# A change to a kernel

A Trainium2 kernel in raw Bass. Each change is traced through the code before it is run; then its result is given, and at the end why.

## The inputs

The reference program's inputs, by name, type and shape:

~~~text
x: float32 [128, 64, 128]
adj: int32 [128, 64, 64]
L0_gnn_W: float32 [128, 128]
L0_gnn_a_src: float32 [128]
L0_gnn_a_dst: float32 [128]
L0_ffn_Wr: float32 [128, 8]
L0_ffn_br: float32 [8]
L0_ffn_ln_g: float32 [8, 128]
L0_ffn_ln_b: float32 [8, 128]
L0_ffn_W1: float32 [8, 128, 512]
L0_ffn_b1: float32 [8, 512]
L0_ffn_W2: float32 [8, 512, 128]
L0_ffn_b2: float32 [8, 128]
L1_gnn_W: float32 [128, 128]
L1_gnn_a: float32 [256, 1]
L1_ffn_gate_w: float32 [128, 8]
L1_ffn_gate_b: float32 [8]
L1_ffn_W1: float32 [8, 128, 256]
L1_ffn_b1: float32 [8, 256]
L1_ffn_W2: float32 [8, 256, 128]
L1_ffn_b2: float32 [8, 128]
~~~

## The kernel

This version passes the check below. Parts that the changes do not touch are left out, as marked.

~~~python
from contextlib import ExitStack
import concourse.bass as bass
from concourse import mybir
ALU = mybir.AluOpType
ACT = mybir.ActivationFunctionType
AX_X = mybir.AxisListType.X
F32 = mybir.dt.float32
F16 = mybir.dt.float16
BF16 = mybir.dt.bfloat16
I32 = mybir.dt.int32
U32 = mybir.dt.uint32
P = 128
D = 128
NODES = 64
N_TOK = 128 * NODES
TILES = 8
BLK = TILES * P
NBLK = N_TOK // BLK
NE = 8
TOP = 2
GRP = 256
GT = GRP // P
NG = 72
CAP = N_TOK + GRP
SPARE = NG * GRP - N_TOK * TOP
ROWS = NE * CAP + SPARE
ROW_W = D + 2
NO_TOKEN = 4 * N_TOK
AHEAD = 4
TURNS = NG // AHEAD - 1
EPS = 1e-5
S_X, S_W, S_H = 1024.0, 64.0, 32.0
HID = [512, 256]
MASKED = [-1.0e9, -9.0e15]
BIG = 3.0e38
C_ID, C_TRI, C_REV, C_TOK, C_BASE, C_G, C_END = 0, 128, 256, 320, 328, 336, 336 + NG
class Chain:
    def __init__(self, eng, sem):
        self.eng, self.sem, self.base, self.k = eng, sem, 0, 0
    def did(self, ins):
        ins.then_inc(self.sem, 1)
        self.k += 1
    def wait(self):
        self.eng.wait_ge(self.sem, self.base + self.k)
    def loop(self, i, first, per):
        self.start = self.base + self.k
        self.base, self.k = self.start + (i - first) * per, 0
    def looped(self, turns, per):
        assert self.k == per, ("signals of a turn", self.k)
        self.base, self.k = self.start + turns * per, 0
def wait_past(eng, sem, value):
    if not (isinstance(value, int) and value <= 0):
        eng.wait_ge(sem, value)
class LayerSems:
    def __init__(self, sem, sems, L):
        self.x_in, self.x_done = sems(f"x_in{L}"), sems(f"x_done{L}")
        self.ve, self.rs = sems(f"ve{L}", 3), sems(f"rs{L}", 3)
        self.xn_ready, self.xT_ps, self.xT_sb = sem(f"xn_ready{L}"), sem(f"xT_ps{L}"), sem(f"xT_sb{L}")
        self.e_ps, self.e_copied, self.e_ready = sem(f"e_ps{L}"), sem(f"e_copied{L}"), sem(f"e_ready{L}")
        self.hs_ps, self.hs_sb = sem(f"hs_ps{L}"), sem(f"hs_sb{L}")
        self.E_sb, self.ET_ps, self.ET_sb = sem(f"E_sb{L}"), sem(f"ET_ps{L}"), sem(f"ET_sb{L}")
        self.att_ps, self.rinv_ready, self.hp_ready = sem(f"att_ps{L}"), sem(f"rinv_ready{L}"), sem(f"hp_ready{L}")
        self.xt_ready, self.xtT_ps, self.xtT_sb = sem(f"xt_ready{L}"), sem(f"xtT_ps{L}"), sem(f"xtT_sb{L}")
        self.lg_done, self.rx_ready, self.rexp = sem(f"lg_done{L}"), sem(f"rx_ready{L}"), sem(f"rexp{L}")
        self.hot_ready, self.rank_done = sem(f"hot_ready{L}"), sem(f"rank_done{L}")
        self.slots_ready, self.x1w_ready = sem(f"slots_ready{L}"), sem(f"x1w_ready{L}")
        self.scattered, self.stored = sems(f"scattered{L}"), sems(f"stored{L}")
        self.tables, self.pads_out = sem(f"tables{L}"), sem(f"pads_out{L}")
        self.g_loaded, self.y_out = sems(f"g_loaded{L}_", AHEAD), sems(f"y_out{L}_", AHEAD)
        self.gT_ps, self.gT_sb = sem(f"gT_ps{L}"), sem(f"gT_sb{L}")
        self.h_ps, self.act_done, self.h_split = sem(f"h_ps{L}"), sem(f"act_done{L}"), sem(f"h_split{L}")
        self.y_done, self.y_ready, self.dst_done = sem(f"y_done{L}"), sem(f"y_ready{L}"), sem(f"dst_done{L}")
DVE_SIGNALS = [86, 74]
ACT_CHAIN_BASE = [0, 3 * NBLK]
def gnn_moe_kernel(nc, x, adj, gW0, a_src, a_dst, Wr0, br0, ln_g, ln_b, W1_0, b1_0, W2_0, b2_0,
                   gW1, a_1, Wr1, br1, W1_1, b1_1, W2_1, b2_1, consts, out):
    NC = [h // P for h in HID]
    row_buf = [nc.dram_tensor(f"row_buf{L}", [ROWS, ROW_W], F32, kind="Internal").ap() for L in range(2)]
    x1_buf = [nc.dram_tensor(f"x1_buf{L}", [N_TOK, ROW_W], F32, kind="Internal").ap() for L in range(2)]
    y_buf = [nc.dram_tensor(f"y_buf{L}", [TOP * N_TOK, D], F32, kind="Internal").ap() for L in range(2)]
    Wr, br, b2 = [Wr0, Wr1], [br0, br1], [b2_0, b2_1]
    W1, W2 = [W1_0, W1_1], [W2_0, W2_1]
    with ExitStack() as ctx:
        def sb(name, shape, dt=F32):
            return ctx.enter_context(nc.sbuf_tensor(name, shape, dt))
        def sem(name):
            return ctx.enter_context(nc.semaphore(name))
        def sems(name, n=2):
            return [sem(f"{name}{k}") for k in range(n)]
        cst = sb("cst", [P, C_END])
        ident = cst[:, C_ID:C_ID + P]
        ident16 = sb("ident16", [P, P], F16)
        tri16 = sb("tri16", [P, P], BF16)
        ones16 = sb("ones16", [P, P], BF16)
# ... lines 95 to 147 left out
        cnt, ng_e, one8, cum = (sb(n, [P, NE]) for n in ("cnt", "ng_e", "one8", "cum"))
        cnt_i, end_i = sb("cnt_i", [P, NE], I32), sb("end_i", [P, NE], I32)
        past = sb("past", [P, NG, NE])
        past_n = sb("past_n", [P, NG, NE])
        grp_e, grp_b, grp_c, grp_r = (sb(n, [P, NG]) for n in ("grp_e", "grp_b", "grp_c", "grp_r"))
        grp_ei, grp_ri = sb("grp_ei", [P, NG], I32), sb("grp_ri", [P, NG], I32)
        g_in = [sb(f"g_in{k}", [P, GT, ROW_W]) for k in range(AHEAD)]
        g_xT = [sb(f"g_xT{q}", [P, 2, GRP], F16) for q in range(2)]
        g_act = [sb(f"g_act{q}", [P, 4, GRP]) for q in range(2)]
        g_h = [sb(f"g_h{q}", [P, 2, 4, GRP], F16) for q in range(2)]
        g_y = [sb(f"g_y{k}", [P, GT, D]) for k in range(AHEAD)]
        g_k = sb("g_k", [P, GT])
        g_dst = [sb(f"g_dst{k}", [P, GT], U32) for k in range(AHEAD)]
        bank = [ctx.enter_context(nc.psum_tensor(f"bank{k}", [P, 512], F32)) for k in range(8)]
        lg_ps = bank[7][:, 0:TILES * NE]
        rank_ps = bank[7][:, 64:64 + TILES * NE]
        tot_ps = bank[7][:, 128:128 + NE]
        sum_ps = bank[7][:, 384:384 + TILES]
        cst_in, vec_in, gw_in, rt_in = sem("cst_in"), sem("vec_in"), sem("gw_in"), sem("rt_in")
        stage_in, stage_used = sem("stage_in"), sem("stage_used")
        set_ready, vecT_ps, vec_ready, set_ps, set_sb, ttl_ps = (
            sem("set_ready"), sem("vecT_ps"), sem("vec_ready"), sem("set_ps"), sem("set_sb"), sem("ttl_ps"))
        dve_chain, act_chain = sem("dve_chain"), sem("act_chain")
        bw_ps, pool_turns = sem("bw_ps"), sem("pool_turns")
        spare_out = sem("spare_out")
        w_ready = sems("w_ready")
        out_st = sems("out_st")
        fin_done, fin_in = sem("fin_done"), sems("fin_in")
        SL = []
        for L in range(2):
            s = LayerSems(sem, sems, L)
            SL.append(s)
        block = ctx.enter_context(nc.Block())
        def table_values(eng, table, g, n, top):
            at = table[0:1, g:g + n] if isinstance(g, int) else table[0:1, bass.ds(g, n)]
            return nc.values_load_multi_w_load_instructions(at, engines=[eng], min_val=0, max_val=top)[1]
        per = 2
# ... lines 185 to 187 left out
        def _(sp):
# ... lines 189 to 197 left out
            def load(L, n, q):
                s = SL[L]
                if L == 0:
                    sp.dma_start(xin[q][:, :, 0:D], tok3(x, n)).then_inc(s.x_in[q], 16)
                else:
                    sp.dma_start(xin[q][:, :, :], tok3(x1_buf[0], n)).then_inc(s.x_in[q], 16)
                    for k in range(TOP):
                        sp.dma_start(yin[q][:, k, :, :], y_buf[0][bass.ds(n * BLK + k * N_TOK, BLK), :].rearrange(
                            "(t p) w -> p t w", p=P)).then_inc(s.x_in[q], 16)
                sp.dma_start(adj_in[q][:, :, :], tok3(adj, n)).then_inc(s.x_in[q], 16)
            def store(L, n, q):
                sp.wait_ge(SL[L].x1w_ready, n + 1)
                sp.dma_start(tok3(x1_buf[L], n), x1w[q][:, :, :]).then_inc(SL[L].stored[q], 16)
            def blocks(L):
# ... lines 212 to 224 left out
                def load_stage(m):
                    k = 2 * L + m
                    if k:
                        sp.wait_ge(stage_used, k)
                    src, width = stages[m]
                    sp.dma_start(w_stage[:, 0:width].rearrange("p (a b) -> p a b", a=src.shape[1]), src).then_inc(stage_in, 16)
# ... lines 231 to 240 left out
            def groups(L):
                s = SL[L]
                for q in range(2):
                    sp.wait_ge(s.scattered[q], 16 * TOP * TILES * NBLK // 2)
                sp.wait_ge(s.tables, 1)
                for e in range(NE):
                    end = sp.value_load(end_i[0:1, e:e + 1], min_val=0, max_val=NE * CAP - GRP)
                    sp.dma_start(row_buf[L][bass.ds(end, GRP), :].rearrange("(t p) w -> p t w", p=P),
                                 pad_row[:, :].unsqueeze(1).to_broadcast([P, GT, ROW_W])).then_inc(s.pads_out, 16)
                sp.wait_ge(s.pads_out, 16 * NE)
                if L == 0:
                    sp.wait_ge(spare_out, 32)
                def load_group(g, k):
                    r = sp.value_load(grp_ri[0:1, bass.ds(g, 1)], min_val=0, max_val=ROWS - GRP)
                    sp.dma_start(g_in[k][:, :, :], row_buf[L][bass.ds(r, GRP), :].rearrange("(t p) w -> p t w", p=P)
                                 ).then_inc(s.g_loaded[k], 16)
                for k in range(AHEAD):
                    load_group(k, k)
                with sp.Fori(0, TURNS) as i:
                    for k in range(AHEAD):
                        g = AHEAD * i + k
                        sp.wait_ge(s.gT_ps, g + 1)
                        sp.wait_ge(s.dst_done, g + 1)
                        load_group(g + AHEAD, k)
            def all_written(L):
                for k in range(AHEAD):
                    sp.wait_ge(SL[L].y_out[k], 16 * GT * NG // AHEAD)
                for q in range(2):
                    sp.wait_ge(SL[L].stored[q], 16 * NBLK // 2)
            blocks(0)
            groups(0)
            all_written(0)
# ... lines 273 to 275 left out
            def load_last(n, q):
                sp.dma_start(xin[q][:, :, :], tok3(x1_buf[1], n)).then_inc(fin_in[q], 16)
                for k in range(TOP):
                    sp.dma_start(yin[q][:, k, :, :], y_buf[1][bass.ds(n * BLK + k * N_TOK, BLK), :].rearrange(
                        "(t p) w -> p t w", p=P)).then_inc(fin_in[q], 16)
            def store_last(n, q):
                sp.wait_ge(fin_done, n + 1)
                sp.dma_start(tok3(out, n), xin[q][:, :, 0:D]).then_inc(out_st[q], 16)
            for n in range(2):
                load_last(n, n)
            with sp.Fori(0, NBLK // per - 1) as i:
                for q in range(2):
                    n = per * i + q
# ... lines 289 to 296 left out
        def _(pool):
            for L in range(2):
                s = SL[L]
                with pool.Fori(0, NBLK // per) as i:
                    for q in range(2):
                        pool.wait_ge(s.slots_ready, per * i + q + 1)
                        pool.sem_inc(pool_turns, 1)
                        for k in range(TOP):
                            for t in range(TILES):
                                pool.indirect_dma_start(
                                    row_buf[L][:, :], bass.IndirectOffsetOnAxis(ap=slot[q][:, k, t:t + 1], axis=0),
                                    pay[q][:, t, :], None).then_inc(s.scattered[q], 16)
                with pool.Fori(0, NG // AHEAD) as i:
                    for k in range(AHEAD):
                        pool.wait_ge(s.y_ready, AHEAD * i + k + 1)
                        pool.wait_ge(s.dst_done, AHEAD * i + k + 1)
                        pool.sem_inc(pool_turns, 1)
                        for t in range(GT):
                            pool.indirect_dma_start(
                                y_buf[L][:, :], bass.IndirectOffsetOnAxis(ap=g_dst[k][:, t:t + 1], axis=0),
                                g_y[k][:, t, :], None, bounds_check=TOP * N_TOK - 1, oob_is_err=False
                            ).then_inc(s.y_out[k], 16)
        @block.tensor
        def _(pe):
            pe.wait_ge(vec_in, 16 * 7)
            pe.wait_ge(cst_in, 16)
            nc.tensor.transpose(bank[0][:, 0:68], vec_rows[:, :], ident[0:68, 0:68]).then_inc(vecT_ps, 1)
            pe.wait_ge(gw_in, 32)
            for L in range(2):
                last = nc.tensor.transpose(bank[1][:, L * P:(L + 1) * P], gw[L][:, :], ident)
            last.then_inc(set_ps, 1)
            pe.wait_ge(vec_ready, 1)
            for k in range(4):
                lhsT = gw[0] if k < 2 else gwT[1]
                last = nc.tensor.matmul(bank[2][:, k * NODES:(k + 1) * NODES], lhsT[:, :], att_vec[:, k, :],
                                        start=True, stop=True)
            last.then_inc(ttl_ps, 1)
            pe.wait_ge(set_sb, 1)
            pe.wait_ge(rt_in, 16 * 6)
            def transpose_tiles(src):
                for t in range(TILES):
                    last = nc.tensor.transpose(bank[t // 4][:, (t % 4) * P:(t % 4 + 1) * P], src[:, t, :], ident)
                return last
            def block_step(L, n):
                s = SL[L]
                w_h = gwT[0] if L == 0 else gw[1]
                pe.wait_ge(s.xn_ready, n + 1)
                transpose_tiles(xn).then_inc(s.xT_ps, 1)
                pe.wait_ge(s.xT_sb, n + 1)
                halves = xnT[:, :, :].rearrange("p t (g j) -> p t g j", g=2)
                for g in range(2):
                    nc.tensor.matmul(bank[2][g * NODES:(g + 1) * NODES, :], to_score[:, 2 * L + 1, :], halves[:, :, g, :],
                                     start=True, stop=False, skip_group_check=True)
                for t in range(TILES):
                    last = nc.tensor.matmul(bank[2][:, t * NODES:(t + 1) * NODES], xnT[:, t, :], to_score[:, 2 * L, :],
                                            start=False, stop=(t == TILES - 1), skip_group_check=True)
                last.then_inc(s.e_ps, 1)
                for t in range(TILES):
                    last = nc.tensor.matmul(bank[3 + t // 4][:, (t % 4) * P:(t % 4 + 1) * P], xnT[:, t, :], w_h[:, :],
                                            start=True, stop=True)
                last.then_inc(s.hs_ps, 1)
                pe.wait_ge(s.E_sb, n + 1)
                transpose_tiles(pair_e).then_inc(s.ET_ps, 1)
                pe.wait_ge(s.hs_sb, n + 1)
                pe.wait_ge(s.ET_sb, n + 1)
                for t in range(TILES):
                    nc.tensor.matmul(bank[5 + t // 4][:, (t % 4) * P:(t % 4 + 1) * P], pair_eT[:, t, :], h_sb[:, t, :],
                                     start=True, stop=True)
                    last = nc.tensor.matmul(sum_ps[:, t:t + 1], pair_eT[:, t, :], ones[:, :], start=True, stop=True)
                last.then_inc(s.att_ps, 1)
                pe.wait_ge(s.xt_ready, n + 1)
                transpose_tiles(xn).then_inc(s.xtT_ps, 1)
                pe.wait_ge(s.xtT_sb, n + 1)
                for t in range(TILES):
                    last = nc.tensor.matmul(lg_ps[:, t * NE:(t + 1) * NE], xnT[:, t, :], wr[L][:, :], start=True, stop=True)
                last.then_inc(s.lg_done, 1)
                pe.wait_ge(s.hot_ready, n + 1)
                hot_v = hot_any[:, :, :].rearrange("p t e -> p (t e)")
                nc.tensor.matmul(rank_ps, tri16[:, :], hot_v, start=True, stop=False, skip_group_check=True)
                for d in range(1, TILES):
                    nc.tensor.matmul(rank_ps[:, d * NE:], ones16[:, :], hot_v[:, 0:(TILES - d) * NE],
                                     start=False, stop=(d == TILES - 1), skip_group_check=True)
                for t in range(TILES):
                    last = nc.tensor.matmul(tot_ps, ones16[:, :], hot_v[:, t * NE:(t + 1) * NE],
                                            start=(t == 0), stop=(t == TILES - 1), skip_group_check=True)
                last.then_inc(s.rank_done, 1)
            def groups(L):
                s = SL[L]
                x_ps = [bank[b][:, 0:GRP].bitcast(F16).rearrange("p (h n) -> p h n", h=2) for b in (4, 7)]
                def to_feature_rows(k, turn):
                    q, turn = k % 2, turn + k // AHEAD
                    pe.wait_ge(s.g_loaded[k % AHEAD], 16 * (turn + 1))
                    rows16 = g_in[k % AHEAD][:, :, :].bitcast(F16)
                    for hl in range(2):
                        for t in range(GT):
                            last = nc.tensor.transpose(x_ps[q][:, hl, t * P:(t + 1) * P],
                                                       rows16[:, t, hl * D:(hl + 1) * D], ident16[:, :])
                    last.then_inc(s.gT_ps, 1)
                def experts(g, n):
                    return table_values(mybir.EngineType.PE, grp_ei, g, n, NE - 1)
                def up(g, q, e):
                    pe.wait_ge(s.gT_sb, g + 1)
                    w = w1[L][:, :, :, :].rearrange("p e a h -> p (e a h)")
                    for c in range(NC[L]):
                        dst = bank[2 * q + c // 2][:, (c % 2) * GRP:(c % 2 + 1) * GRP]
                        for m, (wp, xp) in enumerate(((0, 0), (0, 1), (1, 0))):
                            last = nc.tensor.matmul(dst, w[:, bass.ds(e * (2 * HID[L]) + (wp * HID[L] + c * P), P)],
                                                    g_xT[q][:, xp, :], start=(m == 0), stop=(m == 2))
                        if c % 2:
                            last.then_inc(s.h_ps, 1)
                def down(g, q, e):
                    w = w2[L][:, :, :, :, :].rearrange("p e c a d -> p (e c a d)")
                    pe.wait_ge(s.h_split, (NC[L] // 2) * (g + 1))
                    for t in range(GT):
                        m = 0
                        for c in range(NC[L]):
                            for wp, hp in ((0, 0), (0, 1), (1, 0)):
                                last = nc.tensor.matmul(
                                    bank[5 + q][:, t * D:(t + 1) * D], g_h[q][:, hp, c, t * P:(t + 1) * P],
                                    w[:, bass.ds(e * (2 * HID[L]) + (2 * c + wp) * D, D)],
                                    start=(m == 0), stop=(m == 3 * NC[L] - 1))
                                m += 1
                    last.then_inc(s.y_done, 1)
                pe.wait_ge(s.tables, 1)
                pe.wait_ge(w_ready[L], 1)
                to_feature_rows(0, 0)
                to_feature_rows(1, 0)
                up(0, 0, experts(0, 1)[0])
                def step(g, k, turn, e, e_next):
                    if e_next is not None:
                        if not (turn is TURNS and k > 1):
                            to_feature_rows(k + 2, turn)
                        up(g + 1, (k + 1) % 2, e_next)
                    down(g, k % 2, e)
                with pe.Fori(0, TURNS) as i:
                    es = experts(AHEAD * i, AHEAD + 1)
                    for k in range(AHEAD):
                        step(AHEAD * i + k, k, i, es[k], es[k + 1])
                es = (*experts(NG - AHEAD, AHEAD), None)
                for k in range(AHEAD):
                    step(NG - AHEAD + k, k, TURNS, es[k], es[k + 1])
            for L in range(2):
                with pe.Fori(0, NBLK // per) as i:
                    for q in range(2):
                        block_step(L, per * i + q)
                if L == 0:
                    pe.wait_ge(stage_in, 16)
                    for e in range(NE):
                        for c in range(NC[0]):
                            k = e * NC[0] + c
                            last = nc.tensor.matmul(bank[0][:, k:k + 1], w_stage[:, e * HID[0] + c * P:e * HID[0] + (c + 1) * P],
                                                    vec_cols[:, V_B + e:V_B + e + 1], start=True, stop=True)
                    last.then_inc(bw_ps, 1)
                groups(L)
        @block.scalar
        def _(act):
            ch = Chain(act, act_chain)
            act.wait_ge(set_sb, 1)
            def copy_banks(b, dst):
                for k in range(2):
                    last = nc.scalar.activation(dst[:, 4 * k:4 * k + 4, :], bank[b + k][:, :].rearrange("p (t d) -> p t d", d=P),
                                                ACT.Copy)
                return last
            def rsqrt_guess(s, k, n):
                act.wait_ge(s.ve[k], n + 1)
                ch.did(nc.scalar.activation(ln_v[:, :], ve[:, :], ACT.Ln))
                ch.wait()
                nc.scalar.activation(rs0[:, :], ln_v[:, :], ACT.Exp, scale=-0.5).then_inc(s.rs[k], 1)
            def block_step(L, n):
                s = SL[L]
                rsqrt_guess(s, 0, n)
                act.wait_ge(s.xT_ps, n + 1)
                copy_banks(0, xnT).then_inc(s.xT_sb, 1)
                act.wait_ge(s.e_ps, n + 1)
                nc.scalar.activation(e_sb[:, :], bank[2][:, :], ACT.Copy).then_inc(s.e_copied, 1)
                act.wait_ge(s.hs_ps, n + 1)
                copy_banks(3, h_sb).then_inc(s.hs_sb, 1)
                act.wait_ge(s.e_ready, n + 1)
                for g in range(2):
                    r = slice(g * NODES, (g + 1) * NODES)
                    last = nc.scalar.activation(pair_e[r, :, r], e_dif[r, :].rearrange("p (t j) -> p t j", j=NODES), ACT.Exp)
                last.then_inc(s.E_sb, 1)
                act.wait_ge(s.ET_ps, n + 1)
                copy_banks(0, pair_eT).then_inc(s.ET_sb, 1)
                if L == 1:
                    act.wait_ge(s.rinv_ready, n + 1)
                    for t in range(TILES):
                        last = nc.scalar.activation(h_new[:, t, :], bank[5 + t // 4][:, (t % 4) * P:(t % 4 + 1) * P],
                                                    ACT.Relu, scale=rinv[:, t:t + 1])
                    last.then_inc(s.hp_ready, 1)
                rsqrt_guess(s, 1, n)
                act.wait_ge(s.xtT_ps, n + 1)
                copy_banks(0, xnT).then_inc(s.xtT_sb, 1)
                if L == 0:
                    rsqrt_guess(s, 2, n)
                act.wait_ge(s.rx_ready, n + 1)
                nc.scalar.activation(rex[:, :, :], rx[:, :, :], ACT.Exp).then_inc(s.rexp, 1)
            def groups(L):
                s = SL[L]
                x_ps = [bank[b][:, 0:GRP].bitcast(F16).rearrange("p (h n) -> p h n", h=2) for b in (4, 7)]
                def copy_x(g, q):
                    act.wait_ge(s.gT_ps, g + 1)
                    nc.scalar.activation(g_xT[q][:, :, :], x_ps[q], ACT.Copy).then_inc(s.gT_sb, 1)
                def gelu(g, q, e):
                    for c in range(NC[L]):
                        if c % 2 == 0:
                            act.wait_ge(s.h_ps, NC[L] // 2 * g + c // 2 + 1)
                        nc.scalar.activation(g_act[q][:, c, :], bank[2 * q + c // 2][:, (c % 2) * GRP:(c % 2 + 1) * GRP],
                                             ACT.Gelu, bias=b1_cols[L][:, bass.ds(e * NC[L] + c, 1)],
                                             scale=1.0 / (S_X * S_W)).then_inc(s.act_done, 1)
                def experts(g, n):
                    return table_values(mybir.EngineType.Activation, grp_ei, g, n, NE - 1)
                act.wait_ge(s.tables, 1)
                act.wait_ge(w_ready[L], 1)
                copy_x(0, 0)
                copy_x(1, 1)
                gelu(0, 0, experts(0, 1)[0])
                with act.Fori(0, TURNS) as i:
                    es = experts(AHEAD * i + 1, AHEAD)
                    for k in range(AHEAD):
                        copy_x(AHEAD * i + k + 2, k % 2)
                        gelu(AHEAD * i + k + 1, (k + 1) % 2, es[k])
                es = experts(NG - AHEAD + 1, AHEAD - 1)
                for k in range(AHEAD - 1):
                    if k < 2:
                        copy_x(NG - AHEAD + k + 2, k % 2)
                    gelu(NG - AHEAD + k + 1, (k + 1) % 2, es[k])
            for L in range(2):
                with act.Fori(0, NBLK // per) as i:
                    base = ACT_CHAIN_BASE[L]
                    for q in range(2):
                        ch.base, ch.k = base + (per * i + q) * (3 - L), 0
                        block_step(L, per * i + q)
                groups(L)
        @block.vector
        def _(dve):
            ch = Chain(dve, dve_chain)
            V = nc.vector
# ... lines 535 to 539 left out
            ch.wait()
            V.memset(pad_row[:, D:D + 1], float(NO_TOKEN)).then_inc(set_ready, 1)
            dve.wait_ge(cst_in, 16)
            V.tensor_copy(ident16[:, :], ident)
# ... lines 544 to 547 left out
            dve.wait_ge(vecT_ps, 1)
            ch.did(V.tensor_copy(vec_cols[:, :], bank[0][:, 0:68]))
            ch.wait()
            V.tensor_scalar(gain[:, :], vec_cols[:, V_G:V_G + NE], S_W, None, ALU.mult)
# ... lines 552 to 554 left out
            V.tensor_copy(gwT[0][:, :], bank[1][:, 0:P])
            V.tensor_copy(gwT[1][:, :], bank[1][:, P:2 * P]).then_inc(vec_ready, 1)
            dve.wait_ge(ttl_ps, 1)
            V.tensor_copy(to_score[:, :, :], bank[2][:, 0:4 * NODES].rearrange("p (k j) -> p k j", j=NODES)).then_inc(set_sb, 1)
            dve.wait_ge(set_sb, 1)
            dve.wait_ge(rt_in, 16 * 6)
            rev = cst[:, C_REV:C_REV + TILES * NE].rearrange("p (t e) -> p t e", e=NE)
            bc = lambda ap: ap.unsqueeze(2).to_broadcast([P, TILES, NE])
            def normalise(s, k, n, src, dst):
# ... lines 564 to 575 left out
                ch.wait()
                V.tensor_scalar(ve[:, :], var[:, :], 1.0 / D, EPS, ALU.mult, ALU.add).then_inc(s.ve[k], 1)
                dve.wait_ge(s.rs[k], n + 1)
                ch.did(V.tensor_tensor(nt1[:, :], rs0[:, :], rs0[:, :], ALU.mult))
# ... lines 580 to 588 left out
            def add_experts(src, y):
                for k in range(TOP):
                    for t in range(TILES):
                        last = V.scalar_tensor_tensor(src[:, t, 0:D], y[:, k, t, :], src[:, t, D + k:D + k + 1],
                                                      src[:, t, 0:D], ALU.mult, ALU.add)
                    if k == 0:
                        ch.did(last)
                        ch.wait()
                return last
            def block_step(L, i, n, q):
                s = SL[L]
                dve.wait_ge(s.x_in[q], (32 if L == 0 else 64) * (i + 1))
                src = xin[q][:, :, 0:D]
                if L == 1:
# ... lines 603 to 615 left out
                V.tensor_tensor(e_dif[:, :].rearrange("p (t j) -> p t j", j=NODES), e3,
                                e_max[:, :].unsqueeze(2).to_broadcast([P, TILES, NODES]), ALU.subtract).then_inc(s.e_ready, 1)
                dve.wait_ge(s.att_ps, n + 1)
                V.reciprocal(rinv[:, :], sum_ps).then_inc(s.rinv_ready, 1)
# ... lines 620 to 647 left out
                def first_max(val, vmax, eq, cand, cmax, k):
                    ch.wait()
                    ch.did(V.tensor_reduce(vmax[:, :], val[:, :, :], AX_X, ALU.max))
                    ch.wait()
                    ch.did(V.tensor_tensor(eq[:, :, :], val[:, :, :], bc(vmax[:, :]), ALU.is_equal))
                    ch.wait()
                    ch.did(V.tensor_tensor(cand[:, :, :], eq[:, :, :], rev, ALU.mult))
                    ch.wait()
                    ch.did(V.tensor_reduce(cmax[:, :], cand[:, :, :], AX_X, ALU.max))
                    ch.wait()
                    ch.did(V.tensor_tensor(hot[:, k, :, :], cand[:, :, :], bc(cmax[:, :]), ALU.is_equal))
# ... lines 659 to 663 left out
                ch.wait()
                V.tensor_tensor(hot_any[:, :, :], hot[:, 0, :, :], hot[:, 1, :, :], ALU.add).then_inc(s.hot_ready, 1)
                V.tensor_tensor(rx[:, :, 0:NE], lg[:, :, :], bc(l_max[:, :]), ALU.subtract)
                V.tensor_tensor(rx[:, :, NE], l_max2[:, :], l_max[:, :], ALU.subtract).then_inc(s.rx_ready, 1)
                dve.wait_ge(s.rank_done, n + 1)
                ch.did(V.tensor_tensor(pos[:, :, :], rank_ps.rearrange("p (t e) -> p t e", e=NE),
# ... lines 670 to 720 left out
            def split_weights(L):
                dve.wait_ge(stage_in, 16 * (2 * L + 1))
                if L == 0:
                    dve.wait_ge(bw_ps, 1)
                    V.tensor_tensor(b1_cols[0][:, :], bank[0][:, 0:NE * NC[0]], vec_cols[:, 0:NE * NC[0]], ALU.add)
                for part in range(2):
                    for e in range(NE):
                        st = w_stage[:, e * HID[L]:(e + 1) * HID[L]]
                        scale = gain[:, e:e + 1] if L == 0 else S_W
                        if part == 0:
                            last = V.tensor_scalar(w1[L][:, e, 0, :], st, scale, None, ALU.mult)
                        else:
                            last = V.scalar_tensor_tensor(w1[L][:, e, 1, :], st, scale, w1[L][:, e, 0, :], ALU.mult, ALU.subtract)
                    if part == 0:
                        ch.did(last)
                        ch.wait()
                last.then_inc(stage_used, 1)
                dve.wait_ge(stage_in, 16 * (2 * L + 2))
                st = w_stage[:, 0:NE * NC[L] * D].rearrange("p (ec d) -> p ec d", d=D)
                hi, lo = (w2[L][:, :, :, k, :].rearrange("p e c d -> p (e c) d") for k in range(2))
                ch.did(V.tensor_scalar(hi, st, S_W, None, ALU.mult))
                ch.wait()
                V.scalar_tensor_tensor(lo, st, S_W, hi, ALU.mult, ALU.subtract).then_inc(w_ready[L], 1)
                dve.wait_ge(w_ready[L], 1)
                V.memset(g_k[:, :], 0.0).then_inc(stage_used, 1)
            def groups(L):
                s = SL[L]
                half = NC[L] // 2
                def split(g, q):
                    part = [slice(2 * hf, 2 * hf + 2) for hf in range(half)]
                    for hf in range(half):
                        dve.wait_ge(s.act_done, NC[L] * g + 2 * hf + 2)
                        ch.did(V.tensor_scalar(g_h[q][:, 0, part[hf], :], g_act[q][:, part[hf], :], S_H, None, ALU.mult))
                    for hf in range(half):
                        if hf == 0:
                            ch.wait()
                        V.scalar_tensor_tensor(g_h[q][:, 1, part[hf], :], g_act[q][:, part[hf], :], S_H,
                                               g_h[q][:, 0, part[hf], :], ALU.mult, ALU.subtract).then_inc(s.h_split, 1)
                def experts(g, n):
                    return table_values(mybir.EngineType.DVE, grp_ei, g, n, NE - 1)
                def finish(g, k, turn, e):
                    q = k % 2
                    dve.wait_ge(s.g_loaded[k], 16 * (turn + 1))
                    wait_past(dve, s.y_out[k], 16 * GT * turn)
                    wait_past(dve, s.dst_done, g)
                    ch.did(V.tensor_scalar(g_k[:, :], g_in[k][:, :, D + 1], grp_e[:, bass.ds(g, 1)], float(N_TOK),
                                           ALU.not_equal, ALU.mult))
                    ch.wait()
                    V.tensor_tensor(g_dst[k][:, :], g_k[:, :], g_in[k][:, :, D], ALU.add).then_inc(s.dst_done, 1)
                    dve.wait_ge(s.y_done, g + 1)
                    flat = b2_bc[L][:, :, :].rearrange("p e d -> p (e d)")
                    V.scalar_tensor_tensor(g_y[k][:, :, :], bank[5 + q][:, 0:GT * D].rearrange("p (t d) -> p t d", d=D),
                                           1.0 / (S_H * S_W), flat[:, bass.ds(e * D, D)].unsqueeze(1).to_broadcast([P, GT, D]),
                                           ALU.mult, ALU.add).then_inc(s.y_ready, 1)
                split(0, 0)
                turn_signals = AHEAD * (NC[L] // 2 + 1)
                def turn(i):
                    es = experts(AHEAD * i, AHEAD)
                    for k in range(AHEAD):
                        split(AHEAD * i + k + 1, (k + 1) % 2)
                        finish(AHEAD * i + k, k, i, es[k])
                turn(0)
                with dve.Fori(1, TURNS) as i:
                    ch.loop(i, 1, turn_signals)
                    turn(i)
                ch.looped(TURNS - 1, turn_signals)
                es = experts(NG - AHEAD, AHEAD)
                for k in range(AHEAD):
                    if k < AHEAD - 1:
                        split(NG - AHEAD + k + 1, (k + 1) % 2)
                    finish(NG - AHEAD + k, k, TURNS, es[k])
            for L in range(2):
                for q in range(2):
                    block_step(L, 0, q, q)
                with dve.Fori(1, NBLK // per) as i:
                    ch.loop(i, 1, DVE_SIGNALS[L])
                    for q in range(2):
                        block_step(L, i, per * i + q, q)
                ch.looped(NBLK // per - 1, DVE_SIGNALS[L])
                if L == 0:
# ... lines 801 to 803 left out
                groups(L)
            with dve.Fori(0, NBLK // per) as i:
                ch.loop(i, 0, 2)
                for q in range(2):
# ... lines 808 to 810 left out
_INS = ['x', 'adj', 'L0_gnn_W', 'L0_gnn_a_src', 'L0_gnn_a_dst', 'L0_ffn_Wr', 'L0_ffn_br', 'L0_ffn_ln_g', 'L0_ffn_ln_b',
        'L0_ffn_W1', 'L0_ffn_b1', 'L0_ffn_W2', 'L0_ffn_b2', 'L1_gnn_W', 'L1_gnn_a', 'L1_ffn_gate_w', 'L1_ffn_gate_b',
        'L1_ffn_W1', 'L1_ffn_b1', 'L1_ffn_W2', 'L1_ffn_b2']
def kernel(**inputs):
    import numpy as _np
    import concourse.bacc as _bacc
    from concourse import mybir as _mybir
    from concourse.bass_utils import run_bass_kernel_spmd as _run
    nc = _bacc.Bacc("TRN2", target_bir_lowering=False, num_devices=1)
    arrays, args = {}, []
    for name in _INS:
# ... lines 822 to 825 left out
        args.append(nc.dram_tensor(f"in_{name}_dram", a.shape, _mybir.dt.from_np(a.dtype), kind="ExternalInput").ap())
# ... lines 827 to 829 left out
    c[:, C_REV:C_REV + TILES * NE] = _np.tile(NE - _np.arange(NE), TILES)
# ... lines 831 to 834 left out
    args.append(nc.dram_tensor("in_consts_dram", c.shape, F32, kind="ExternalInput").ap())
    args.append(nc.dram_tensor("out_0_dram", (N_TOK, D), F32, kind="ExternalOutput").ap())
# ... lines 837 to 840 left out
~~~

## The check

Each version is built for the chip and then run in the instruction-level simulator with its race detector on. The run must end, and the outputs must be finite and agree with the reference within bounds. A version can fail by a data race, a semaphore race, a deadlock, NaN or inf, wrong values, a read of memory that it has not written, or a refusal by the build. The simulator fills memory that was never written with NaN and refuses most reads of bytes that still belong to an earlier tile. The race detector takes semaphore waits and drains, with what follows from them, as order. Queue order serves between TensorE's matmuls and transposes, except in the row-tile case below; on another engine it does not order a compute instruction's write after an earlier compute instruction's read, whatever the distance. It also counts as data races, when nothing orders them, two engines on one PSUM bank and 32-partition quadrant, reads included; two matmuls from different row tiles of one tiling mode into one bank and quadrant; and two Pool instructions in which different Q7 cores both read or both write the same 16 partitions, the cores being counted from each operand's start partition. A wait on an engine's compute instruction covers its earlier compute instructions. Most reads of SBUF or PSUM bytes last written under another tensor's name are refused, padding included.

## Change 1, to the kernel above

~~~diff
--- before.py
+++ after.py
@@ -69,7 +69,7 @@
         self.g_loaded, self.y_out = sems(f"g_loaded{L}_", AHEAD), sems(f"y_out{L}_", AHEAD)
         self.gT_ps, self.gT_sb = sem(f"gT_ps{L}"), sem(f"gT_sb{L}")
         self.h_ps, self.act_done, self.h_split = sem(f"h_ps{L}"), sem(f"act_done{L}"), sem(f"h_split{L}")
-        self.y_done, self.y_ready, self.dst_done = sem(f"y_done{L}"), sem(f"y_ready{L}"), sem(f"dst_done{L}")
+        self.y_done, self.y_ready, self.placed = sem(f"y_done{L}"), sem(f"y_ready{L}"), sem(f"placed{L}")
 DVE_SIGNALS = [86, 74]
 ACT_CHAIN_BASE = [0, 3 * NBLK]
 def gnn_moe_kernel(nc, x, adj, gW0, a_src, a_dst, Wr0, br0, ln_g, ln_b, W1_0, b1_0, W2_0, b2_0,
@@ -154,9 +154,10 @@
         g_in = [sb(f"g_in{k}", [P, GT, ROW_W]) for k in range(AHEAD)]
         g_xT = [sb(f"g_xT{q}", [P, 2, GRP], F16) for q in range(2)]
         g_act = [sb(f"g_act{q}", [P, 4, GRP]) for q in range(2)]
-        g_h = [sb(f"g_h{q}", [P, 2, 4, GRP], F16) for q in range(2)]
+        g_h = [sb(f"g_h{k}", [P, 2, 4, GRP], F16) for k in range(AHEAD)]
         g_y = [sb(f"g_y{k}", [P, GT, D]) for k in range(AHEAD)]
         g_k = sb("g_k", [P, GT])
+        g_row = [sb(f"g_row{k}", [P, GT]) for k in range(AHEAD)]
         g_dst = [sb(f"g_dst{k}", [P, GT], U32) for k in range(AHEAD)]
         bank = [ctx.enter_context(nc.psum_tensor(f"bank{k}", [P, 512], F32)) for k in range(8)]
         lg_ps = bank[7][:, 0:TILES * NE]
@@ -260,7 +261,7 @@
                     for k in range(AHEAD):
                         g = AHEAD * i + k
                         sp.wait_ge(s.gT_ps, g + 1)
-                        sp.wait_ge(s.dst_done, g + 1)
+                        sp.wait_ge(s.placed, g + 1)
                         load_group(g + AHEAD, k)
             def all_written(L):
                 for k in range(AHEAD):
@@ -309,7 +310,6 @@
                 with pool.Fori(0, NG // AHEAD) as i:
                     for k in range(AHEAD):
                         pool.wait_ge(s.y_ready, AHEAD * i + k + 1)
-                        pool.wait_ge(s.dst_done, AHEAD * i + k + 1)
                         pool.sem_inc(pool_turns, 1)
                         for t in range(GT):
                             pool.indirect_dma_start(
@@ -395,6 +395,7 @@
                 def experts(g, n):
                     return table_values(mybir.EngineType.PE, grp_ei, g, n, NE - 1)
                 def up(g, q, e):
+                    wait_past(pe, s.act_done, (g - 1) * NC[L])
                     pe.wait_ge(s.gT_sb, g + 1)
                     w = w1[L][:, :, :, :].rearrange("p e a h -> p (e a h)")
                     for c in range(NC[L]):
@@ -404,37 +405,41 @@
                                                     g_xT[q][:, xp, :], start=(m == 0), stop=(m == 2))
                         if c % 2:
                             last.then_inc(s.h_ps, 1)
-                def down(g, q, e):
+                def down(g, k, e):
                     w = w2[L][:, :, :, :, :].rearrange("p e c a d -> p (e c a d)")
+                    wait_past(pe, s.y_ready, g - 1)
                     pe.wait_ge(s.h_split, (NC[L] // 2) * (g + 1))
                     for t in range(GT):
                         m = 0
                         for c in range(NC[L]):
                             for wp, hp in ((0, 0), (0, 1), (1, 0)):
                                 last = nc.tensor.matmul(
-                                    bank[5 + q][:, t * D:(t + 1) * D], g_h[q][:, hp, c, t * P:(t + 1) * P],
+                                    bank[5 + k % 2][:, t * D:(t + 1) * D], g_h[k][:, hp, c, t * P:(t + 1) * P],
                                     w[:, bass.ds(e * (2 * HID[L]) + (2 * c + wp) * D, D)],
                                     start=(m == 0), stop=(m == 3 * NC[L] - 1))
                                 m += 1
                     last.then_inc(s.y_done, 1)
                 pe.wait_ge(s.tables, 1)
                 pe.wait_ge(w_ready[L], 1)
-                to_feature_rows(0, 0)
-                to_feature_rows(1, 0)
-                up(0, 0, experts(0, 1)[0])
-                def step(g, k, turn, e, e_next):
-                    if e_next is not None:
-                        if not (turn is TURNS and k > 1):
-                            to_feature_rows(k + 2, turn)
-                        up(g + 1, (k + 1) % 2, e_next)
-                    down(g, k % 2, e)
-                with pe.Fori(0, TURNS) as i:
-                    es = experts(AHEAD * i, AHEAD + 1)
+                for k in range(2):
+                    to_feature_rows(k, 0)
+                es = experts(0, 2)
+                up(0, 0, es[0])
+                to_feature_rows(2, 0)
+                up(1, 1, es[1])
+                def turn(i, last=False):
+                    es = experts(AHEAD * i, AHEAD if last else AHEAD + 2)
                     for k in range(AHEAD):
-                        step(AHEAD * i + k, k, i, es[k], es[k + 1])
-                es = (*experts(NG - AHEAD, AHEAD), None)
-                for k in range(AHEAD):
-                    step(NG - AHEAD + k, k, TURNS, es[k], es[k + 1])
+                        g = AHEAD * i + k
+                        if not last or k + 3 < AHEAD:
+                            to_feature_rows(k + 3, i)
+                        if not last or k + 2 < AHEAD:
+                            up(g + 2, k % 2, es[k + 2])
+                        down(g, k, es[k])
+                turn(0)
+                with pe.Fori(1, TURNS) as i:
+                    turn(i)
+                turn(TURNS, last=True)
             for L in range(2):
                 with pe.Fori(0, NBLK // per) as i:
                     for q in range(2):
@@ -498,6 +503,7 @@
                     act.wait_ge(s.gT_ps, g + 1)
                     nc.scalar.activation(g_xT[q][:, :, :], x_ps[q], ACT.Copy).then_inc(s.gT_sb, 1)
                 def gelu(g, q, e):
+                    wait_past(act, s.h_split, (g - 1) * (NC[L] // 2))
                     for c in range(NC[L]):
                         if c % 2 == 0:
                             act.wait_ge(s.h_ps, NC[L] // 2 * g + c // 2 + 1)
@@ -508,19 +514,22 @@
                     return table_values(mybir.EngineType.Activation, grp_ei, g, n, NE - 1)
                 act.wait_ge(s.tables, 1)
                 act.wait_ge(w_ready[L], 1)
-                copy_x(0, 0)
-                copy_x(1, 1)
-                gelu(0, 0, experts(0, 1)[0])
+                for k in range(2):
+                    copy_x(k, k)
+                es = experts(0, 2)
+                gelu(0, 0, es[0])
+                copy_x(2, 0)
+                gelu(1, 1, es[1])
+                def turn(i, last=False):
+                    n = 2 if last else AHEAD
+                    es = experts(AHEAD * i + 2, n)
+                    for k in range(n):
+                        if not last or k == 0:
+                            copy_x(AHEAD * i + k + 3, (k + 1) % 2)
+                        gelu(AHEAD * i + k + 2, k % 2, es[k])
                 with act.Fori(0, TURNS) as i:
-                    es = experts(AHEAD * i + 1, AHEAD)
-                    for k in range(AHEAD):
-                        copy_x(AHEAD * i + k + 2, k % 2)
-                        gelu(AHEAD * i + k + 1, (k + 1) % 2, es[k])
-                es = experts(NG - AHEAD + 1, AHEAD - 1)
-                for k in range(AHEAD - 1):
-                    if k < 2:
-                        copy_x(NG - AHEAD + k + 2, k % 2)
-                    gelu(NG - AHEAD + k + 1, (k + 1) % 2, es[k])
+                    turn(i)
+                turn(TURNS, last=True)
             for L in range(2):
                 with act.Fori(0, NBLK // per) as i:
                     base = ACT_CHAIN_BASE[L]
@@ -743,52 +752,57 @@
                 V.scalar_tensor_tensor(lo, st, S_W, hi, ALU.mult, ALU.subtract).then_inc(w_ready[L], 1)
                 dve.wait_ge(w_ready[L], 1)
                 V.memset(g_k[:, :], 0.0).then_inc(stage_used, 1)
+                dve.wait_ge(stage_used, 2 * (L + 1))
             def groups(L):
                 s = SL[L]
                 half = NC[L] // 2
-                def split(g, q):
+                def place(g, k, turn):
+                    dve.wait_ge(s.g_loaded[k], 16 * (turn + 1))
+                    wait_past(dve, s.placed, g)
+                    ch.did(V.tensor_scalar(g_k[:, :], g_in[k][:, :, D + 1], grp_e[:, bass.ds(g, 1)], float(N_TOK),
+                                           ALU.not_equal, ALU.mult))
+                    ch.wait()
+                    V.tensor_tensor(g_row[k][:, :], g_k[:, :], g_in[k][:, :, D], ALU.add).then_inc(s.placed, 1)
+                def split(g, k):
                     part = [slice(2 * hf, 2 * hf + 2) for hf in range(half)]
+                    a = g_act[k % 2]
                     for hf in range(half):
                         dve.wait_ge(s.act_done, NC[L] * g + 2 * hf + 2)
-                        ch.did(V.tensor_scalar(g_h[q][:, 0, part[hf], :], g_act[q][:, part[hf], :], S_H, None, ALU.mult))
+                        ch.did(V.tensor_scalar(g_h[k][:, 0, part[hf], :], a[:, part[hf], :], S_H, None, ALU.mult))
                     for hf in range(half):
                         if hf == 0:
                             ch.wait()
-                        V.scalar_tensor_tensor(g_h[q][:, 1, part[hf], :], g_act[q][:, part[hf], :], S_H,
-                                               g_h[q][:, 0, part[hf], :], ALU.mult, ALU.subtract).then_inc(s.h_split, 1)
+                        V.scalar_tensor_tensor(g_h[k][:, 1, part[hf], :], a[:, part[hf], :], S_H,
+                                               g_h[k][:, 0, part[hf], :], ALU.mult, ALU.subtract).then_inc(s.h_split, 1)
                 def experts(g, n):
                     return table_values(mybir.EngineType.DVE, grp_ei, g, n, NE - 1)
                 def finish(g, k, turn, e):
-                    q = k % 2
-                    dve.wait_ge(s.g_loaded[k], 16 * (turn + 1))
                     wait_past(dve, s.y_out[k], 16 * GT * turn)
-                    wait_past(dve, s.dst_done, g)
-                    ch.did(V.tensor_scalar(g_k[:, :], g_in[k][:, :, D + 1], grp_e[:, bass.ds(g, 1)], float(N_TOK),
-                                           ALU.not_equal, ALU.mult))
-                    ch.wait()
-                    V.tensor_tensor(g_dst[k][:, :], g_k[:, :], g_in[k][:, :, D], ALU.add).then_inc(s.dst_done, 1)
+                    dve.wait_ge(s.placed, g + 1)
+                    V.tensor_copy(g_dst[k][:, :], g_row[k][:, :])
                     dve.wait_ge(s.y_done, g + 1)
                     flat = b2_bc[L][:, :, :].rearrange("p e d -> p (e d)")
-                    V.scalar_tensor_tensor(g_y[k][:, :, :], bank[5 + q][:, 0:GT * D].rearrange("p (t d) -> p t d", d=D),
+                    V.scalar_tensor_tensor(g_y[k][:, :, :], bank[5 + k % 2][:, 0:GT * D].rearrange("p (t d) -> p t d", d=D),
                                            1.0 / (S_H * S_W), flat[:, bass.ds(e * D, D)].unsqueeze(1).to_broadcast([P, GT, D]),
                                            ALU.mult, ALU.add).then_inc(s.y_ready, 1)
-                split(0, 0)
-                turn_signals = AHEAD * (NC[L] // 2 + 1)
-                def turn(i):
+                for k in range(2):
+                    place(k, k, 0)
+                    split(k, k)
+                turn_signals = AHEAD * (half + 1)
+                def turn(i, last=False):
                     es = experts(AHEAD * i, AHEAD)
                     for k in range(AHEAD):
-                        split(AHEAD * i + k + 1, (k + 1) % 2)
-                        finish(AHEAD * i + k, k, i, es[k])
+                        g, a = AHEAD * i + k, (k + 2) % AHEAD
+                        if not last or k + 2 < AHEAD:
+                            place(g + 2, a, i + (k + 2) // AHEAD)
+                            split(g + 2, a)
+                        finish(g, k, i, es[k])
                 turn(0)
                 with dve.Fori(1, TURNS) as i:
                     ch.loop(i, 1, turn_signals)
                     turn(i)
                 ch.looped(TURNS - 1, turn_signals)
-                es = experts(NG - AHEAD, AHEAD)
-                for k in range(AHEAD):
-                    if k < AHEAD - 1:
-                        split(NG - AHEAD + k + 1, (k + 1) % 2)
-                    finish(NG - AHEAD + k, k, TURNS, es[k])
+                turn(TURNS, last=True)
             for L in range(2):
                 for q in range(2):
                     block_step(L, 0, q, q)
~~~

### Trace

1. Diff, hunk by hunk.
 - `dst_done` becomes `placed`; the semaphore count is unchanged.
 - `g_h` goes from 2 to AHEAD=4 buffers. `g_row[4]` (F32, [P,2]) is new.
 - SP: the reload of `g_in[k]` waits `placed` instead of `dst_done`.
 - Pool: the `dst_done` wait is removed; `y_ready` remains.
 - PE: `up` gains an `act_done` wait and `down` a `y_ready` wait. `up` now runs two groups ahead and the transposes three. Banks are 0-3 (up), 4/7 (x_ps), 5/6 (down).
 - ACT: `gelu` gains an `h_split` wait; `copy_x` runs three ahead.
 - DVE: a `stage_used` wait follows the `g_k` memset. `finish` is divided into `place` and `finish`; `place` and `split` run two ahead.

2. Trips, with TURNS = 72/4-1 = 17.
 - PE prologue: rows 0, 1, up 0, rows 2, up 1. Turn 0, k=0: rows 3, up 2, down 0. At i=16, k=3: rows 70, up 69, down 67. Last turn: rows 71 (k=0 only), up 70 and 71, down 68..71.
 - `experts(64, 6)` reads entries 64..69, below 72. The last `experts(68, 4)` supplies es[2] and es[3] for up 70 and 71.
 - ACT prologue: copies 0, 1, gelu 0, copy 2, gelu 1. i=0 starts with copy 3, gelu 2; i=16 ends with copy 70, gelu 69. Last: copy 71, gelu 70, gelu 71.
 - DVE: place/split 0 and 1, then at step g place/split g+2 and finish g; the last turn places 70 and 71. All three engines cover 72 groups once.

3. Is Pool's read of `g_dst[k]` still ordered? DVE issues `V.tensor_copy(g_dst[k]...)` before the instruction that increments `y_ready`. A wait on that later instruction covers the earlier copy, so `pool.wait_ge(s.y_ready, ...)` orders both `g_dst` and `g_y`. Overwriting `g_dst[k]` four groups later follows `y_out[k]` >= 32*turn, which both earlier DMAs of each turn must complete to reach.

4. `g_row[k]`: the copy in `finish(g)` follows `wait_ge(s.placed, g + 1)`, so its input has landed. The rewrite is `place(g+4)`, at step g+2. It waits `placed` >= g+4, thus place g+3, issued in step g+1 after the copy of `finish(g)`. That wait covers the earlier copy, so the write after read has a semaphore and does not rely on queue order. The F32 to U32 copy is an ordinary SBUF cast.

5. `g_k`: place g waits `placed` >= g, ordering its write after the previous `tensor_tensor` read. For place 0 that wait is skipped and the memset precedes it. `stage_used` receives two increments per layer, so the new wait at 2 and then 4 reaches exactly the memset. `grp_e` is read after `g_loaded`, which SP can signal only past `s.tables`. Where group_tables places that signal is left out.

6. `g_in[k]`: place reads it after `g_loaded[k]` >= 16*(turn+1). For k=2 at i, g+2 is group 4(i+1), slot 0, turn i+1, which matches `(k + 2) // AHEAD`. SP reloads after `gT_ps` g+1 and `placed` g+1, so both readers are done and no later increment can satisfy an earlier wait.

7. `g_h`: split G writes slot G%4, last read by down G-4. Split G is in step G-2, and finish G-4 in step G-4 already waited `y_done` G-3. For G=4 this is finish 0. Closed with two steps to spare.

8. `g_act` has two buffers. gelu G overwrites group G-2 after `h_split` >= (G-1)*half. For L=0, G=2: the value 2 is both increments of split 0. For L=1 half=1: the value is 1. Every read by the low-part instructions is included.

9. PSUM.
 - up G reuses the banks of G-2. `act_done` >= (G-1)*NC demands 4 for L=0, G=2, all of gelu 0; for L=1 it demands 2.
 - down G reuses bank 5+G%2; `y_ready` >= G-1 means finish G-2 has read it. For G=2 the value is 1. This wait is needed because split G now precedes finish G-2.
 - rows G+3 reuse the bank of copy G+1; up G+1, a step earlier, waited `gT_sb` G+2. In the prologue, rows 2 follow up 0, which waited `gT_sb` 1.

10. Is `g_xT` overwritten under a matmul? copy G+3 replaces G+1 after `gT_ps` G+4. Rows G+3 are issued in step G, after up G+1 in step G-1. The Trainium skill's TensorE page states that matmuls start and end in program order, so the signal covers up G+1.

11. Could the waits form a cycle? At PE step g: up g+2 needs gelu g, down g needs split g and finish g-2. ACT's gelu g+2 needs split g (DVE step g-2) and up g+2. DVE's split g+2 needs gelu g+2; its finish g needs down g. PE issues up g+2 before down g, and neither needs DVE step g. Copy g+3 precedes gelu g+2 on ACT, but rows g+3 precede up g+2 on PE. Their load needs only `placed` >= g, reached by DVE step g-3. At start, groups 0..3 load freely. At the end, gelu 71 needs split 69, made at DVE step 67. No cycle.

12. Chain counts: each place signals once and each split `half` times, so a turn has 4*(half+1) = 12, then 8; `looped` asserts the same. Prologue signals fall into `self.start`. Expression waits in loops begin positive: PE and DVE at i=1, and ACT's smallest G is 2.

13. Layer change: layer 1's first PE write follows `xn_ready`, a DVE signal after finish 71 and after its `act_done` and `y_done` waits. `g_h`, `g_act` and banks 0-3, 5 and 6 are settled. Banks 4 and 7 were settled by `gT_sb`.

14. Space: `g_h` grows by 2*4096 = 8192 bytes per partition, and `g_row` by 32 before padding. Lines 95 to 147 are left out, so the total cannot be formed; this is a residual risk. The PE holds six expert values instead of five in a turn.

15. Forecast: no printed line yields a fault. The riskiest access is down's overwrite of bank 5/6 while split runs two ahead, closed by `wait_past(pe, s.y_ready, g - 1)`; next is `g_dst` without its own signal, closed by `y_ready`. A pass is expected, with unseen space as the main doubt.

Verdict before the run: it passes the check (chance of passing: 88 in 100).

### Result

The version passed the check.

## Why change 1 passed

A near version failed with a data race:

~~~text
PsumBankConflict: PSUM bank conflict (core 0): PE WRITE(bank4) and the earlier Activation READ(bank4) both use PSUM bank 4, partitions 0-31, and nothing orders them: the earlier instruction is Activation instruction #145 and engine PE is only synchronized with Activation instructions through #144.
Prior Instruction I-4473 : ACT Activation wait:S[gT_ps0]>=1 out=[dt.float16@g_xT0_set:[[512, 128], [1, 512]]] in=[dt.float16@bank4_set:[[1024, 128], [1, 512]], 0, 1, 0] func=ActivationFunctionType.Copy  update:S[gT_sb0]++1
[cut]
~~~

From that version to this one:

~~~diff
--- before.py
+++ after.py
@@ -422,9 +422,10 @@
                 pe.wait_ge(s.tables, 1)
                 pe.wait_ge(w_ready[L], 1)
-                for k in range(3):
+                for k in range(2):
                     to_feature_rows(k, 0)
                 es = experts(0, 2)
-                for k in range(2):
-                    up(k, k, es[k])
+                up(0, 0, es[0])
+                to_feature_rows(2, 0)
+                up(1, 1, es[1])
                 def turn(i, last=False):
                     es = experts(AHEAD * i, AHEAD if last else AHEAD + 2)
~~~

The place most easily broken is the prologue's third transpose. `x_ps` has two banks, `(4, 7)`, so rows 0 and rows 2 both write bank 4, while ACT's `copy_x(0, 0)` reads it. `to_feature_rows` itself waits only on `g_loaded`, which here does not order rows 2 after that copy. Here `up(0, 0, es[0])` stands before `to_feature_rows(2, 0)`, and its `pe.wait_ge(s.gT_sb, g + 1)` with g = 0 holds PE until that copy has signalled. The same holds in the loop: rows g+3 follow up g+1, which waited `gT_sb` g+2.

The near version issued all three transposes first, `for k in range(3)`, before any `up`. Its message names the pair: a PE write of bank 4 and the earlier ACT read, `in=[dt.float16@bank4_set...]`, waiting `gT_ps0>=1` and updating `gT_sb0`, with PE synchronized only through ACT #144, one short of #145.

The deciding rule, two engines on one bank and quadrant without order, comes from the check and the message; the Trainium skill's PSUM page says such a collision is a hardware error. The near version's effect on a chip is not run.

The trace in hindsight. The forecast was right. Step 9 decided it: "In the prologue, rows 2 follow up 0, which waited `gT_sb` 1" is exactly the order the near version lacked. Step 15 ranked the bank 5/6 overwrite as riskiest, but the bank 4 risk had been closed.

Step 11 is false in "Their load needs only `placed` >= g": `load_group(g + 3)` also follows `sp.wait_ge(s.gT_ps, ...)` at g. That is rows g-1, issued by PE in step g-4, so no cycle arises.

Step 14's doubt about space is settled by the build. Step 5 left the `s.tables` signal open, and step 13 rested on the left-out `xn_ready` signal; the simulator pass met no fault in either.

To carry over. When PE transposes are hoisted further ahead over a two-bank PSUM buffer, check in the prologue as well as the loop that a PE wait on the reader's signal precedes the first reuse of each bank.
